# A change to a kernel

A Trainium2 kernel in raw Bass. Each change is traced through the code before it is run; then its result is given, and at the end why.

## The inputs

From the reference program:

~~~python
kernel_name = 'mk_adaln_ffn_d1_seqx_r4_26e5df'
_drawn_inputs = setup_inputs
def setup_inputs(seed: int=0):
    np.random.seed(seed)
    _w = jnp.asarray
    def _rec_inputs():
        import jax
        import jax.numpy as jnp
        _rk = jax.random.key(seed)
        x = -7.109e-05 + 0.9999 * jax.random.normal(jax.random.fold_in(_rk, 1), (128, 64, 1024), jnp.float32)
        _lenS = 64 - jax.random.randint(jax.random.fold_in(_rk, 7), (128,), 0, max(1, 64 // 4) + 1, jnp.int32)
        _lenS2 = 64 - jax.random.randint(jax.random.fold_in(_rk, 8), (128,), 0, max(1, 64 // 4) + 1, jnp.int32)
        itok_B_0_15 = jax.random.randint(jax.random.fold_in(_rk, 11), (128,), 0, 16, jnp.int32)
        return (x, itok_B_0_15)
    x, itok_B_0_15 = _rec_inputs()
    def _L0_cond_setup():
        import jax, jax.numpy as jnp
        import numpy as np
        B, C, T = (64, 64, 1024)
        S, D = (16, 64)
        key = jax.random.key(seed)
        k1, k2, k3 = jax.random.split(key, 3)
        x = jax.random.normal(k1, (B, C, T), dtype=jnp.float32)
        condition = jax.random.randint(k2, (B,), 0, S, dtype=jnp.int64)
        bound = float(np.sqrt(6.0 / C))
        weights = jax.random.uniform(k3, (S, C, D), dtype=jnp.float32, minval=-bound, maxval=bound)
        return {'x': x, 'condition': condition, 'weights': weights}
    _L0_cond_all = _L0_cond_setup()
    _L0_cond_in = {k: v for k, v in _L0_cond_all.items() if k in ('weights',)}
    del _L0_cond_all
    def _L0_ffn_setup():
        import jax, jax.numpy as jnp
        import numpy as np
        BATCH, TOK, DIM, OUT = (4, 512, 1024, 1024)
        E, R, TOP_K = (8, 16, 2)
        SCALING = 16.0 / R
        key = jax.random.key(seed)
        ks = jax.random.split(key, 6)
        return {'x': jax.random.normal(ks[0], (BATCH, TOK, DIM), dtype=jnp.float32), 'W_base': jax.random.normal(ks[1], (OUT, DIM), dtype=jnp.float32) / np.sqrt(DIM), 'b_base': jax.random.normal(ks[2], (OUT,), dtype=jnp.float32) * 0.01, 'W_gate': jax.random.normal(ks[3], (E, DIM), dtype=jnp.float32) * 0.01, 'A': jax.random.normal(ks[4], (E, R, DIM), dtype=jnp.float32) / np.sqrt(DIM), 'B': jax.random.normal(ks[5], (OUT, OUT // OUT * R * 0 + R), dtype=jnp.float32)[None].repeat(E, 0) * 0.0 + jax.random.normal(ks[5], (E, OUT, R), dtype=jnp.float32) * 0.02}
    _L0_ffn_all = _L0_ffn_setup()
    _L0_ffn_in = {k: v for k, v in _L0_ffn_all.items() if k in ('W_base', 'b_base', 'W_gate', 'A', 'B')}
    del _L0_ffn_all
    return {'x': x, 'itok_B_0_15': itok_B_0_15, 'L0_cond_weights': _L0_cond_in['weights'], 'L0_ffn_W_base': _L0_ffn_in['W_base'], 'L0_ffn_b_base': _L0_ffn_in['b_base'], 'L0_ffn_W_gate': _L0_ffn_in['W_gate'], 'L0_ffn_A': _L0_ffn_in['A'], 'L0_ffn_B': _L0_ffn_in['B']}
def setup_inputs(seed=0):
    import zlib
    import numpy as np
    out = dict(_drawn_inputs(seed))
    spreads = {}
    factors = {'L0_ffn_b_base': 8.0}
    for name, (base, spread) in spreads.items():
        noise = np.random.default_rng([zlib.crc32(name.encode()), seed]).standard_normal(out[name].shape)
        drawn = base * np.exp(spread * noise) if base else spread * noise
        out[name] = jnp.asarray(drawn.astype(out[name].dtype))
    for name, factor in factors.items():
        out[name] = (out[name] * factor).astype(out[name].dtype)
    return out
~~~

## The kernel

This version passes the check below. Parts that the changes do not touch are left out, as marked.

~~~python
from contextlib import ExitStack
import concourse.bass as bass
from concourse import mybir
F32 = mybir.dt.float32
F32R = mybir.dt.float32r
I32 = mybir.dt.int32
U32 = mybir.dt.uint32
BF16 = mybir.dt.bfloat16
ALU = mybir.AluOpType
ACT = mybir.ActivationFunctionType
P = 128
BANK = 512
BASE_COLS = [312, 448, 264]
L, Q, R = 0, 1, 2
B11, B21, B22, NT4, T1, T2, T3 = range(7)
A11, A12, A21, A22 = range(4)
WARM_UP = 10
def adaln_ffn(nc, x, x_t, cond, cond_w, w_t, b_t, b_base, out):
    ROWS, T = x.shape
    C, S, D = cond_w.shape
    ER, O = b_t.shape
    COLS = w_t.shape[1]
    HG = COLS - O
# ... lines 24 to 26 left out
    KT = T // P
    KH = KT // 2
    PAIRS = TILES // 2
    width = [n + HG * (c == L) for c, n in enumerate(BASE_COLS)]
# ... lines 31 to 34 left out
    NS = width[Q]
    assert C == D == P // 2 and ER == P and E == 8 and sum(BASE_COLS) == O and width[L] == NS <= BANK
    with ExitStack() as ctx:
        def sb(name, shape, dt=F32):
            return ctx.enter_context(nc.sbuf_tensor(name, shape, dt))
        def shared(name, other, shape):
            with nc.sbuf_tensor(name, shape, F32) as whole:
# ... lines 42 to 52 left out
        r_hi = sb("r_hi", [P, KT, width[R]], F32R)
        r_raw, r_lo = shared("r_raw", "r_lo", [P, KT, width[R]])
# ... lines 55 to 59 left out
        raw = [sb(f"raw{j}", [P, KH, P]) for j in range(4)]
        a_hi = [sb(f"a_hi{j}", [P, KH, P], F32R) for j in range(4)]
        a_lo = [sb(f"a_lo{j}", [P, KH, P], F32R) for j in range(4)]
# ... lines 63 to 67 left out
        z_sum, z_lo = zip(*[shared(f"z_sum{t}", f"z_lo{t}", [P, COLS]) for t in range(2)])
# ... lines 69 to 80 left out
        ps_1 = psum("ps_1")
        ps_6 = psum("ps_6")
        ps_5 = psum("ps_5")
        ps_r = psum("ps_r")
# ... lines 85 to 88 left out
        s2_hi, s2_lo, s2 = s_hi[S2_AT], s_lo[S2_AT], s_sum[S2_AT]
        s3_hi, s3_lo, s3 = s_hi[S3_AT], s_lo[S3_AT], s_sum[S3_AT]
        s1_hi, s1_lo, s1 = s_hi[S1_AT], s_lo[S1_AT], s_sum[S1_AT]
# ... lines 92 to 96 left out
        s_w_in = {g: [sem(f"w{g}_in{h}") for h in range(2)] for g in ("B11", "B21", "B12", "B22")}
# ... lines 98 to 106 left out
        s_r_lo = sem("r_lo_made")
        s_b_hi = sem("b_hi_made")
        s_b_lo = sem("b_lo_made")
        s_w0_hi = {g: sem(f"{g}_hi_made") for g in ("B11", "B21", "B12", "B22")}
        s_w0_lo = {g: sem(f"{g}_lo_made") for g in ("B11", "B21", "B12", "B22")}
        s_t_sum = {t: sem(f"T{t}_summed") for t in (1, 2, 3, 4)}
        s_t_hi = {t: sem(f"T{t}_hi_made") for t in (1, 2, 3, 4)}
        s_t_lo = {t: sem(f"T{t}_lo_made") for t in (1, 2, 3, 4)}
        s_raw_in = [sem(f"raw{j}_in") for j in range(4)]
        s_a_hi = [sem(f"a{j}_hi_ready") for j in range(4)]
        s_a_lo = [sem(f"a{j}_lo_ready") for j in range(4)]
        s_s_sum = {j: sem(f"S{j}_summed") for j in (1, 2, 3, 4)}
        s_s_hi = {j: sem(f"S{j}_hi_ready") for j in (1, 2, 3, 4)}
        s_s_lo = {j: sem(f"S{j}_lo_ready") for j in (1, 2, 3, 4)}
        s_p = {j: sem(f"P{j}_summed") for j in (1, 2, 3, 4, 5, 6, 7)}
        s_r_sum = [sem(f"zR{t}_summed") for t in range(2)]
        s_q_half = sem("pair0_zaQ_half")
        s_p1_out = sem("P1_copied")
        s_u2 = sem("P1_P6_added")
        s_u3 = sem("P1_P6_P7_added")
        s_z_sum = {(t, c): sem(f"z{t}{c}_added") for t, c in ((0, Q), (1, L), (1, Q))}
        s_z_hi = [[sem(f"z{t}{c}_hi_ready") for c in range(3)] for t in range(2)]
        s_z_lo = [[sem(f"z{t}{c}_lo_ready") for c in range(3)] for t in range(2)]
# ... lines 130 to 135 left out
        s_mixed = [[sem(f"mixed{t}{c}") for c in range(3)] for t in range(2)]
# ... lines 137 to 148 left out
        s_hwt_lo = sem("hwt_lo_ready")
# ... lines 150 to 152 left out
        def cols(c):
            return slice(at[c], at[c] + width[c])
# ... lines 155 to 160 left out
        def pairs(engine, first, step):
            first()
            with engine.Fori(2, PAIRS - 1) as p:
                step(p, False)
            step(PAIRS - 1, True)
        block = ctx.enter_context(nc.Block())
        @block.sync
        def _(sp):
            w_src = w_t.rearrange("(k p) n -> p k n", p=P)
            home = {"B11": (T1, 0, L), "B21": (NT4, 1, L), "B12": (T3, 0, Q), "B22": (T2, 1, Q)}
            def load_w(g):
                at_g, half, c = home[g]
                for h in range(2):
                    sp.dma_start(w_sum[:, at_g, ks(h), :],
                                 w_src[:, half * KH + 2 * h:half * KH + 2 * h + 2, cols(c)]).then_inc(s_w_in[g][h], 16)
            def load_r(j):
                sp.dma_start(r_raw[:, ks(j), :], w_src[:, ks(j), cols(R)]).then_inc(s_r_in[j], 16)
            def load_raw(p, j):
                tile, half = 2 * p + j // 2, j % 2
                src = x_t[tile] if isinstance(tile, int) else \
                    x_t[bass.ds(tile, 1)].rearrange("a p k r -> (a p) k r")
                sp.dma_start(raw[j][:], src[:, half * KH:(half + 1) * KH, :]).then_inc(s_raw_in[j], 16)
            def load_x(p, t):
                sp.dma_start(o_sb[t][:], x[bass.ds((2 * p + t) * P, P), :]).then_inc(s_x_in[t], 16)
            def store(p, t):
                sp.wait_ge(s_out[t][(Q, R)[t]], p + 1)
# ... lines 187 to 199 stand in the diff
            load_w("B12")
            load_w("B22")
            for j in (A11, A21, A22):
                sp.wait_ge(s_a_lo[j], 1)
                load_raw(1, j)
            for c in range(3):
                sp.dma_start(bias[:, at[c]:at[c] + BASE_COLS[c]],
                             b_base[:, base(c)].to_broadcast([P, BASE_COLS[c]])).then_inc(s_bias_in, 16)
            sp.dma_start(b_raw[:], b_t).then_inc(s_b_in, 16)
            load_x(0, 0)
            sp.wait_ge(s_a_lo[A12], 1)
            load_raw(1, A12)
            load_x(0, 1)
            def step(p, last, first=False):
# ... lines 214 to 220 stand in the diff
                if not last:
                    sp.wait_ge(s_a_lo[A21], p + 1)
                    load_raw(p + 1, A21)
                    sp.wait_ge(s_a_lo[A22], p + 1)
# ... lines 225 to 232 stand in the diff
                load_x(p, 1)
            pairs(sp, lambda: step(1, False, True), step)
            for t, c in ((0, L), (0, R), (0, Q), (1, L), (1, Q), (1, R)):
                sp.wait_ge(s_out[t][c], PAIRS)
                sp.dma_start(out[(TILES - 2 + t) * P:(TILES - 1 + t) * P, base(c)], o_sb[t][:, base(c)])\
                    .then_inc(s_stored[t], 16)
            sp.wait_ge(s_stored[0], 16 * (PAIRS + 2))
            sp.wait_ge(s_stored[1], 16 * (PAIRS + 2))
        @block.gpsimd
        def _(pool):
# ... lines 243 to 247 left out
            pool.wait_ge(s_mix_clear, 3)
            pool.affine_select(out=ident[:], in_=ident[:], compare_op=ALU.not_equal, fill=1.0, base=0,
                               pattern=[[-1, P]], channel_multiplier=1).then_inc(s_ident, 1)
            def a_rest(p, j):
# ... lines 252 to 258 stand in the diff
                pool.wait_ge(s_raw_in[A22], 16 * p + 16)
                if not early:
# ... lines 261 to 267 stand in the diff
                                   ALU.subtract).then_inc(s_s_sum[2], 1)
            def sum_s3(p, early=False):
                pool.wait_ge(s_raw_in[A11], 16 * p + 16)
                pool.wait_ge(s_raw_in[A21], 16 * p + 16)
                if not early:
# ... lines 273 to 279 stand in the diff
                for b in range(2):
                    c = pool.value_load(cond_sb[0:1, bass.ds(p * 4 + t * 2 + b, 1)], min_val=0, max_val=S - 1)
                    part = slice(b * C, (b + 1) * C)
                    if b == 1:
                        pool.wait_ge(s_mix_half[t], p + 1)
                    pool.tensor_copy(mix[t][part, :, b * D:(b + 1) * D],
# ... lines 286 to 292 stand in the diff
            for t in range(2):
                fetch_mix(0, t)
            def prepare(p):
                a_rest(p, A11)
                a_rest(p, A12)
                sum_s3(p)
                sum_s1(p)
                s_rest(p, 3, s3[:], s3_hi, s3_lo)
                sum_s2(p)
# ... lines 302 to 316 stand in the diff
                pool.wait_ge(s_mixed[0][Q], p)
                fetch_mix(p, 0)
                pool.wait_ge(s_mixed[1][R], p)
                fetch_mix(p, 1)
# ... lines 321 to 327 stand in the diff
            act.wait_ge(s_one, 1)
            act.activation(e[:], one[:, 0:1], ACT.Exp).then_inc(s_warm, 1)
            def a_top(p, j):
# ... lines 331 to 337 stand in the diff
                act.copy(r_hi[:, ks(j), :], r_raw[:, ks(j), :]).then_inc(s_r_hi, 1)
            def w_top(g, to, at_g, h):
                act.wait_ge(s_w_in[g][h], 16)
                act.copy(w_hi[:, to, ks(h), :], w_sum[:, at_g, ks(h), :]).then_inc(s_w0_hi[g], 1)
            def t_top(t, at_g):
                act.wait_ge(s_t_sum[t], 1)
                act.copy(w_hi[:, at_g], w_sum[:, at_g]).then_inc(s_t_hi[t], 1)
# ... lines 345 to 351 stand in the diff
                    act.wait_ge(s_out[1 - t][c], p + t)
                act.copy(ps_out[c][:, 0:width[c]], bias[:, cols(c)]).then_inc(s_seed[c], 1)
            def exps(i):
                act.wait_ge(s_top, i + 1)
                act.activation(e[:], top[:, 0:1], ACT.Exp, bias=top[:, 1:2], scale=-1.0).then_inc(s_e, 1)
            def hwt_top(i):
                act.wait_ge(s_hwt, i + 1)
# ... lines 359 to 378 stand in the diff
                w_top("B12", T3, T3, h)
            act.wait_ge(s_p[2], 1)
            z_top(0, L, ps_1[:, 0:NS])
            w_top("B22", B22, T2, 0)
            act.wait_ge(s_p[4], 1)
            z_top(1, L, ps_6[:, 0:NS])
            w_top("B22", B22, T2, 1)
# ... lines 386 to 388 left out
            seed(0, 0, L, True)
            seed(0, 0, R, True)
            seed(0, 0, Q, True)
            t_top(1, T1)
# ... lines 393 to 402 stand in the diff
            a_top(1, A12)
            act.wait_ge(s_p[5], 1)
            z_top(1, Q, ps_r[:, 0:NS])
# ... lines 406 to 448 stand in the diff
                act.wait_ge(s_p[1], p + 1)
                act.copy(z_sum[1][:, cols(L)], ps_1[:, 0:NS]).then_inc(s_p1_out, 1)
                hwt_top(2 * p - 1)
                act.wait_ge(s_p[6], p + 1)
                sum_top(p, 4, raw[A12][:], s2_hi)
                act.wait_ge(s_p[2], p + 1)
                z_top(0, L, ps_1[:, 0:NS])
                seed(p, 0, L)
                act.wait_ge(s_r_sum[0], p + 1)
                z_top(0, R, ps_r[:, 0:width[R]])
                seed(p, 0, R)
                seed(p, 0, Q)
                if not last:
                    a_top(p + 1, A11)
                exps(2 * p)
                if not last:
                    a_top(p + 1, A12)
                    sum_top(p + 1, 3, s3[:], s3_hi)
# ... lines 467 to 480 left out
                act.wait_ge(s_r_sum[1], p + 1)
# ... lines 482 to 488 left out
            act.wait_ge(s_r_sum[1], PAIRS)
            z_top(1, R, ps_r[:, 0:width[R]])
        @block.vector
        def _(dve):
# ... lines 493 to 495 left out
            def r_rest(j):
                dve.wait_ge(s_r_hi, j + 1)
                dve.tensor_tensor(r_lo[:, ks(j), :], r_raw[:, ks(j), :], as_f32(r_hi[:, ks(j), :]),
                                  ALU.subtract).then_inc(s_r_lo, 1)
            def w_rest(g, hi, lo, at_g, h):
                dve.wait_ge(s_w0_hi[g], h + 1)
                dve.tensor_tensor(w_target(lo)[:, ks(h), :], w_sum[:, at_g, ks(h), :],
                                  as_f32(w_hi[:, hi, ks(h), :]), ALU.subtract).then_inc(s_w0_lo[g], 1)
# ... lines 504 to 508 left out
            def t_rest(t, at_g):
                dve.wait_ge(s_t_hi[t], 1)
                dve.tensor_tensor(w_lo[:, at_g], w_sum[:, at_g], as_f32(w_hi[:, at_g]),
                                  ALU.subtract).then_inc(s_t_lo[t], 1)
            def z_rest(p, t, c, whole):
                dve.wait_ge(s_z_hi[t][c], p + 1)
                dve.tensor_tensor(z_lo[t][:, cols(c)], whole, as_f32(z_hi[t][:, cols(c)]),
                                  ALU.subtract).then_inc(s_z_lo[t][c], 1)
            def added_rest(p, t, c):
                z_rest(p, t, c, z_sum[t][:, cols(c)])
            def add(bank, other, to):
                return dve.tensor_tensor(to, bank[:, 0:NS], other, ALU.add)
            p1 = z_sum[1][:, cols(L)]
            u2 = z_sum[0][:, cols(Q)]
            u3 = z_sum[1][:, cols(Q)]
            def hwt_rest(i):
                dve.wait_ge(s_hwt_hi, i + 1)
                dve.tensor_tensor(hwt_lo[:], ps_hwt[:, 0:P], as_f32(hwt_hi[:]), ALU.subtract).then_inc(s_hwt_lo, 1)
            def output(p, t, c):
                dve.wait_ge(s_x_in[t], 16 * p + 16)
                dve.wait_ge(s_out_mm[t][c], p + 1)
                dve.tensor_tensor(o_sb[t][:, base(c)], ps_out[c][:, 0:BASE_COLS[c]], o_sb[t][:, base(c)],
                                  ALU.add).then_inc(s_out[t][c], 1)
            def rank_experts(p, t):
                i = 2 * p + t
                h, logits = ps_out[L][:, H_AT:L_AT], ps_out[L][:, L_AT:L_AT + E]
                dve.wait_ge(s_mixed[t][L], p + 1)
                dve.tensor_copy(h_sb[:, 0:ER // 2], h[:, 0:ER // 2]).then_inc(s_h, 1)
                dve.max(top[:], logits).then_inc(s_top, 1)
                dve.wait_ge(s_top, i + 1)
                dve.tensor_copy(h_sb[:, ER // 2:], h[:, ER // 2:]).then_inc(s_h, 1)
                dve.max_index(top_at[:], top[:], logits).then_inc(s_top_at, 1)
                dve.wait_ge(s_top_at, i + 1)
                for eq, j in ((eq0[:], 0), (ps_eq1, 1)):
                    dve.tensor_tensor(eq, ps_expert, top_at[:, j:j + 1].to_broadcast([P, E]),
                                      ALU.is_equal).then_inc(s_eq, 1)
            def weigh_experts(p, t):
                i = 2 * p + t
                dve.wait_ge(s_e, i + 1)
                dve.tensor_scalar(den[:], e[:], 1.0, None, ALU.add).then_inc(s_den, 1)
                dve.wait_ge(s_eq, 2 * i + 2)
                dve.scalar_tensor_tensor(ps_route, ps_eq1, e[:], eq0[:],
                                         ALU.mult, ALU.add).then_inc(s_route, 1)
                dve.wait_ge(s_den, i + 1)
                dve.reciprocal(e_inv[:], den[:]).then_inc(s_e_inv, 1)
                dve.wait_ge(s_h, 2 * i + 2)
                dve.wait_ge(s_route, i + 1)
                dve.wait_ge(s_e_inv, i + 1)
                dve.scalar_tensor_tensor(hw[:].rearrange("p (e r) -> p e r", e=E),
# ... lines 558 to 571 stand in the diff
            dve.tensor_tensor(table[:, :, 1, :], table_raw[:], as_f32(table[:, :, 0, :]),
                              ALU.subtract).then_inc(s_table_lo, 1)
            z_rest(0, 0, L, ps_1[:, 0:NS])
            w_rest("B22", B22, B22, T2, 0)
            z_rest(0, 1, L, ps_6[:, 0:NS])
            w_rest("B22", B22, B22, T2, 1)
            dve.wait_ge(s_iota, 1)
            dve.tensor_copy(ps_expert, expert[:]).then_inc(s_expert, 1)
            dve.wait_ge(s_w0_lo["B11"], 2)
            t_sum(1, T1, T3, T1)
            dve.wait_ge(s_w0_lo["B12"], 2)
            t_sum(3, T3, T2, T3)
            dve.wait_ge(s_expert, 1)
            rank_experts(0, 0)
            weigh_experts(0, 0)
            dve.wait_ge(s_b_hi, 1)
            dve.tensor_tensor(b_lo[:], b_raw[:], as_f32(b_hi[:]), ALU.subtract).then_inc(s_b_lo, 1)
            hwt_rest(0)
            z_rest(0, 0, Q, ps_5[:, 0:NS])
            output(0, 0, L)
            z_rest(0, 1, Q, ps_r[:, 0:NS])
            output(0, 0, R)
            output(0, 0, Q)
            dve.wait_ge(s_t_sum[1], 1)
            dve.wait_ge(s_t_sum[3], 1)
            dve.wait_ge(s_w0_lo["B22"], 2)
            t_sum(2, T2, T2, T1)
            rank_experts(0, 1)
            weigh_experts(0, 1)
            dve.wait_ge(s_t_sum[2], 1)
# ... lines 602 to 646 stand in the diff
                output(p - 1, 1, L)
                z_rest(p, 0, L, ps_1[:, 0:NS])
                output(p - 1, 1, Q)
                output(p - 1, 1, R)
                z_rest(p, 0, R, ps_r[:, 0:width[R]])
                rank_experts(p, 0)
                dve.wait_ge(s_p[7], p + 1)
# ... lines 654 to 660 stand in the diff
                add(ps_6, p1, p1).then_inc(s_z_sum[1, L], 1)
# ... lines 662 to 668 stand in the diff
                output(p, 0, R)
                rank_experts(p, 1)
                if last:
                    weigh_experts(p, 1)
                    output(p, 0, Q)
                    return
                z_rest(p, 1, R, ps_r[:, 0:width[R]])
                output(p, 0, Q)
                weigh_experts(p, 1)
            pairs(dve, first, step)
            hwt_rest(TILES - 1)
            z_rest(PAIRS - 1, 1, R, ps_r[:, 0:width[R]])
            for c in (L, Q, R):
                output(PAIRS - 1, 1, c)
        @block.tensor
        def _(pe):
            def product(bank, hi, lo, u_hi, u_lo, opens, closes, goes_on=False, halfway=None):
                for k in range(KH):
                    if k == KH // 2 and halfway:
                        halfway()
                    for q, (a, w) in enumerate(((hi, u_hi), (hi, u_lo), (lo, u_hi))):
                        mm = pe.matmul(bank[:, 0:w.shape[-1]], a[:, k, :], w[:, k, :],
# ... lines 691 to 693 left out
            def strassen(bank, hi, lo, g, opens, halfway=None):
                return product(bank, hi, lo, w_hi[:, g], w_lo[:, g], opens, True, not opens, halfway)
            def plain_r(bank, t, half, opens, closes):
                part = slice(half * KH, (half + 1) * KH)
                return product(bank, a_hi[2 * t + half], a_lo[2 * t + half], r_hi[:, part], r_lo[:, part],
                               opens, closes)
            def mix_chunk(p, t, c):
                pe.wait_ge(s_z_lo[t][c], p + 1)
                pe.wait_ge(s_mix[t], p + 1)
                pe.wait_ge(s_seed[c], 2 * p + t + 1)
                for q, (m, z) in enumerate(((0, z_hi), (0, z_lo), (1, z_hi))):
                    mm = pe.matmul(ps_out[c][:, 0:width[c]], mix[t][:, m, :], z[t][:, cols(c)],
                                   start=False, stop=(q == 2), skip_group_check=True)
                mm.then_inc(s_mixed[t][c], 1)
            def turn_hw(i):
                pe.wait_ge(s_hw, i + 1)
                pe.transpose(ps_hwt[:, 0:P], hw[:], ident[:]).then_inc(s_hwt, 1)
            def lora(t, c):
                for q, (h, b) in enumerate(((hwt_hi, b_hi), (hwt_hi, b_lo), (hwt_lo, b_hi))):
                    mm = pe.matmul(ps_out[c][:, 0:BASE_COLS[c]], h[:], b[:, base(c)], start=False,
                                   stop=(q == 2), skip_group_check=True)
                mm.then_inc(s_out_mm[t][c], 1)
# ... lines 716 to 732 stand in the diff
                              "B12": (w_hi[:, T3], w_hi[:, T2]), "B22": (w_hi[:, B22], w_lo[:, B22])}[g]
                a = 2 * t + half
                for k in range(KH):
                    if k == KH // 2 and halfway:
                        halfway()
                    if k % 2 == 0:
                        pe.wait_ge(s_w0_lo[g], k // 2 + 1)
                    for q, (u, v) in enumerate(((a_hi, u_hi), (a_hi, u_lo), (a_lo, u_hi))):
                        mm = pe.matmul(bank[:, 0:NS], u[a][:, k, :], v[:, k, :],
# ... lines 742 to 753 stand in the diff
            first_q(ps_5, 0, 0, "B12").then_inc(s_q_half, 1)
            pe.wait_ge(s_z_lo[0][R], 1)
            first_q(ps_r, 1, 0, "B12").then_inc(s_p[7], 1)
            mix_chunk(0, 0, L)
            first_q(ps_5, 0, 1, "B22").then_inc(s_p[3], 1)
            mix_chunk(0, 0, R)
            pe.wait_ge(s_ident, 1)
            first_q(ps_r, 1, 1, "B22", lambda: turn_hw(0)).then_inc(s_p[5], 1)
            pe.wait_ge(s_b_lo, 1)
            pe.wait_ge(s_hwt_lo, 1)
            lora(0, L)
            lora(0, R)
            mix_chunk(0, 0, Q)
            lora(0, Q)
# ... lines 768 to 823 stand in the diff
                lora(1, L)
                lora(1, Q)
                lora(1, R)
# ... lines 827 to 843 stand in the diff
                lora(0, R)
                pe.wait_ge(s_a_lo[A21], p + 1)
                plain_r(ps_r, 1, 0, True, False)
                mix_chunk(p, 1, L)
                if not last:
                    plain_r(ps_r, 1, 1, False, True).then_inc(s_r_sum[1], 1)
                mix_chunk(p, 0, Q)
                lora(0, Q)
            pairs(pe, first, step)
            p = PAIRS - 1
            plain_r(ps_r, 1, 1, False, True).then_inc(s_r_sum[1], 1)
            turn_hw(2 * p + 1)
            mix_chunk(p, 1, Q)
            pe.wait_ge(s_hwt_lo, 2 * p + 2)
            lora(1, L)
            lora(1, Q)
            mix_chunk(p, 1, R)
# ... lines 861 to 890 left out
~~~

## The check

Each version is built for the chip and then run in the instruction-level simulator with its race detector on. The run must end, and the outputs must be finite and agree with the reference within bounds. A version can fail by a data race, a semaphore race, a deadlock, NaN or inf, wrong values, a read of memory that it has not written, or a refusal by the build. The simulator fills memory that was never written with NaN and refuses most reads of bytes that still belong to an earlier tile. The race detector takes semaphore waits and drains, with what follows from them, as order. Queue order serves between TensorE's matmuls and transposes, except in the row-tile case below; on another engine it does not order a compute instruction's write after an earlier compute instruction's read, whatever the distance. It also counts as data races, when nothing orders them, two engines on one PSUM bank and 32-partition quadrant, reads included; two matmuls from different row tiles of one tiling mode into one bank and quadrant; and two Pool instructions in which different Q7 cores both read or both write the same 16 partitions, the cores being counted from each operand's start partition. A wait on an engine's compute instruction covers its earlier compute instructions. Most reads of SBUF or PSUM bytes last written under another tensor's name are refused, padding included.

## Change 1, to the kernel above

~~~diff
--- before.py
+++ after.py
@@ -187,13 +187,13 @@
                 sp.dma_start(out[bass.ds((2 * p + t) * P, P), :], o_sb[t][:]).then_inc(s_stored[t], 16)
             load_raw(0, A11)
             load_r(0)
+            load_raw(0, A21)
             load_r(1)
+            load_w("B11")
             load_raw(0, A12)
+            load_raw(0, A22)
             load_r(2)
             load_r(3)
-            load_raw(0, A21)
-            load_raw(0, A22)
-            load_w("B11")
             load_w("B21")
             for b in range(2):
                 sp.dma_start(table_raw[b * C:(b + 1) * C], cond_w).then_inc(s_table_in, 16)
@@ -214,7 +214,7 @@
                 if first:
                     sp.wait_ge(s_a_lo[A11], 2)
                 elif not last:
-                    sp.wait_ge(s_s_sum[2], p)
+                    sp.wait_ge(s_s_sum[2], p - 1)
                 if not last:
                     load_raw(p + 1, A11)
                 store(p - 1, 0)
@@ -225,8 +225,11 @@
                     load_raw(p + 1, A22)
                 sp.wait_ge(s_stored[0], 16 * p)
                 load_x(p, 0)
+                if first:
+                    sp.wait_ge(s_a_lo[A12], 2)
+                elif not last:
+                    sp.wait_ge(s_s_lo[4], p - 1)
                 if not last:
-                    sp.wait_ge(s_s_lo[4], p)
                     load_raw(p + 1, A12)
                 store(p - 1, 1)
                 sp.wait_ge(s_stored[1], 16 * p)
@@ -252,7 +255,7 @@
                 pool.wait_ge(s_a_hi[j], p + 1)
                 pool.tensor_tensor(a_lo[j][:], raw[j][:], as_f32(a_hi[j][:]), ALU.subtract).then_inc(s_a_lo[j], 1)
             def s_rest(p, j, whole, hi, lo):
-                pool.wait_ge(s_s_hi[j], p)
+                pool.wait_ge(s_s_hi[j], p - 1)
                 pool.tensor_tensor(lo[:], whole, as_f32(hi[:]), ALU.subtract).then_inc(s_s_lo[j], 1)
             def sum_s1(p, early=False):
                 pool.wait_ge(s_raw_in[A21], 16 * p + 16)
@@ -261,7 +264,7 @@
                     pool.wait_ge(s_p[5], p)
                 pool.tensor_tensor(s1[:], raw[A21][:], raw[A22][:], ALU.add).then_inc(s_s_sum[1], 1)
             def sum_s2(p, early=False):
-                pool.wait_ge(s_s_sum[1], p)
+                pool.wait_ge(s_s_sum[1], p - 1)
                 if not early:
                     pool.wait_ge(s_p[3], p)
                 pool.tensor_tensor(s2[:], s1[:], raw[A11][:],
@@ -273,7 +276,7 @@
                     pool.wait_ge(s_p[7], p)
                 pool.tensor_tensor(s3[:], raw[A11][:], raw[A21][:], ALU.subtract).then_inc(s_s_sum[3], 1)
             def sum_s4(p):
-                pool.wait_ge(s_s_sum[2], p)
+                pool.wait_ge(s_s_sum[2], p - 1)
                 pool.wait_ge(s_a_lo[A12], p + 1)
                 pool.tensor_tensor(raw[A12][:], raw[A12][:], s2[:], ALU.subtract).then_inc(s_s_sum[4], 1)
             def fetch_mix(p, t):
@@ -286,7 +289,7 @@
                                      table[part, bass.ds(c, 1), :, :].rearrange("p a h d -> p (a h) d"))\
                         .then_inc((s_mix_half, s_mix)[b][t], 1)
                 pool.wait_ge(s_mix[t], p + 1)
-            for j in (A11, A12, A21, A22):
+            for j in (A11, A21, A12, A22):
                 a_rest(0, j)
             pool.wait_ge(s_cond_in, 16)
             pool.wait_ge(s_table_lo, 1)
@@ -302,15 +305,24 @@
                 sum_s4(p)
                 s_rest(p, 2, s2[:], s2_hi, s2_lo)
                 s_rest(p, 1, s1[:], s1_hi, s1_lo)
-            sum_s3(1, True)
-            sum_s1(1, True)
-            sum_s2(1, True)
             a_rest(1, A11)
             a_rest(1, A12)
-            sum_s4(1)
-            s_rest(1, 3, s3[:], s3_hi, s3_lo)
-            s_rest(1, 1, s1[:], s1_hi, s1_lo)
-            s_rest(1, 2, s2[:], s2_hi, s2_lo)
+            a_rest(1, A21)
+            a_rest(1, A22)
+            def first():
+                pool.wait_ge(s_mixed[0][Q], 1)
+                fetch_mix(1, 0)
+                pool.wait_ge(s_mixed[1][R], 1)
+                fetch_mix(1, 1)
+                sum_s3(2, True)
+                sum_s1(2, True)
+                a_rest(2, A11)
+                a_rest(2, A12)
+                sum_s2(2, True)
+                sum_s4(2)
+                s_rest(2, 3, s3[:], s3_hi, s3_lo)
+                s_rest(2, 2, s2[:], s2_hi, s2_lo)
+                s_rest(2, 1, s1[:], s1_hi, s1_lo)
             def step(p, last):
                 a_rest(p, A21)
                 a_rest(p, A22)
@@ -321,7 +333,7 @@
                 s_rest(p, 4, raw[A12][:], s2_hi, s2_lo)
                 if not last:
                     prepare(p + 1)
-            pairs(pool, lambda: step(1, False), step)
+            pairs(pool, first, step)
         @block.scalar
         def _(act):
             act.dma_start(cond_sb[:], cond).then_inc(s_cond_in, 16)
@@ -331,7 +343,7 @@
                 act.wait_ge(s_raw_in[j], 16 * p + 16)
                 act.copy(a_hi[j][:], raw[j][:]).then_inc(s_a_hi[j], 1)
             def sum_top(p, j, whole, hi):
-                act.wait_ge(s_s_sum[j], p)
+                act.wait_ge(s_s_sum[j], p - 1)
                 act.copy(hi[:], whole).then_inc(s_s_hi[j], 1)
             def r_top(j):
                 act.wait_ge(s_r_in[j], 16)
@@ -345,7 +357,7 @@
             def z_top(t, c, whole):
                 act.copy(z_hi[t][:, cols(c)], whole).then_inc(s_z_hi[t][c], 1)
             def added_top(p, t, c):
-                act.wait_ge(s_z_sum[t, c], p)
+                act.wait_ge(s_z_sum[t, c], p - 1)
                 z_top(t, c, z_sum[t][:, cols(c)])
             def seed(p, t, c, first=False):
                 if not first:
@@ -359,20 +371,20 @@
                 act.copy(hwt_hi[:], ps_hwt[:, 0:P]).then_inc(s_hwt_hi, 1)
             a_top(0, A11)
             r_top(0)
+            a_top(0, A21)
             r_top(1)
+            for h in range(2):
+                w_top("B11", B11, T1, h)
             a_top(0, A12)
+            a_top(0, A22)
             r_top(2)
             r_top(3)
-            a_top(0, A21)
-            a_top(0, A22)
+            for h in range(2):
+                w_top("B21", B21, NT4, h)
             act.wait_ge(s_r_sum[0], 1)
             z_top(0, R, ps_r[:, 0:width[R]])
-            for h in range(2):
-                w_top("B11", B11, T1, h)
             act.wait_ge(s_r_sum[1], 1)
             z_top(1, R, ps_5[:, 0:width[R]])
-            for h in range(2):
-                w_top("B21", B21, NT4, h)
             act.wait_ge(s_table_in, 32)
             act.copy(table[:, :, 0, :], table_raw[:]).then_inc(s_table_hi, 1)
             for h in range(2):
@@ -393,10 +405,8 @@
             exps(0)
             act.wait_ge(s_b_in, 16)
             act.copy(b_hi[:], b_raw[:]).then_inc(s_b_hi, 1)
-            sum_top(1, 3, s3[:], s3_hi)
             act.wait_ge(s_q_half, 1)
             a_top(1, A11)
-            sum_top(1, 1, s1[:], s1_hi)
             hwt_top(0)
             act.wait_ge(s_p[3], 1)
             z_top(0, Q, ps_5[:, 0:NS])
@@ -406,43 +416,42 @@
             seed(0, 1, L)
             seed(0, 1, R)
             seed(0, 1, Q)
-            sum_top(1, 2, s2[:], s2_hi)
             act.wait_ge(s_p[7], 1)
             a_top(1, A21)
             a_top(1, A22)
             exps(1)
             def first():
-                act.wait_ge(s_p[1], 2)
-                act.copy(z_sum[1][:, cols(L)], ps_1[:, 0:NS]).then_inc(s_p1_out, 1)
-                t_top(2, T2)
-                hwt_top(1)
-                t_top(3, T3)
                 act.wait_ge(s_p[2], 2)
                 z_top(0, L, ps_1[:, 0:NS])
+                hwt_top(1)
                 t_top(4, NT4)
                 seed(1, 0, L)
+                seed(1, 0, Q)
+                seed(1, 0, R)
+                act.wait_ge(s_p[7], 2)
+                t_top(2, T2)
+                exps(2)
+                act.wait_ge(s_p[3], 2)
+                z_top(0, Q, ps_6[:, 0:NS])
+                t_top(3, T3)
                 act.wait_ge(s_r_sum[0], 2)
                 z_top(0, R, ps_r[:, 0:width[R]])
-                seed(1, 0, Q)
-                seed(1, 0, R)
-                act.wait_ge(s_p[6], 2)
-                sum_top(1, 4, raw[A12][:], s2_hi)
+                hwt_top(2)
                 a_top(2, A11)
-                exps(2)
                 a_top(2, A12)
-                added_top(1, 1, Q)
+                act.wait_ge(s_p[5], 2)
+                z_top(1, Q, ps_5[:, 0:NS])
                 sum_top(2, 3, s3[:], s3_hi)
+                sum_top(2, 2, s2[:], s2_hi)
                 sum_top(2, 1, s1[:], s1_hi)
-                added_top(1, 1, L)
-                hwt_top(2)
-                added_top(1, 0, Q)
                 seed(1, 1, L)
-                sum_top(2, 2, s2[:], s2_hi)
-                exps(3)
+                act.wait_ge(s_p[4], 2)
+                z_top(1, L, ps_1[:, 0:NS])
+                seed(1, 1, R)
+                seed(1, 1, Q)
                 act.wait_ge(s_r_sum[1], 2)
                 z_top(1, R, ps_r[:, 0:width[R]])
-                seed(1, 1, R)
-                seed(1, 1, Q)
+                exps(3)
                 a_top(2, A21)
                 a_top(2, A22)
             def step(p, last):
@@ -558,14 +567,16 @@
                                          h_sb[:].rearrange("p (e r) -> p e r", e=E), e_inv[:],
                                          ps_route.unsqueeze(2).to_broadcast([P, E, RANK]),
                                          ALU.mult, ALU.mult).then_inc(s_hw, 1)
-            for j in range(4):
+            for j in range(2):
                 r_rest(j)
             for h in range(2):
                 w_rest("B11", B11, B11, T1, h)
+            for j in range(2, 4):
+                r_rest(j)
+            for h in range(2):
+                w_rest("B21", B21, B21, NT4, h)
             z_rest(0, 0, R, ps_r[:, 0:width[R]])
             z_rest(0, 1, R, ps_5[:, 0:width[R]])
-            for h in range(2):
-                w_rest("B21", B21, B21, NT4, h)
             for h in range(2):
                 w_rest("B12", T3, None, T3, h)
             dve.wait_ge(s_table_hi, 1)
@@ -602,45 +613,30 @@
             dve.wait_ge(s_w0_lo["B21"], 2)
             t_sum(4, NT4, NT4, T2)
             def first():
+                t_rest(1, T1)
+                z_rest(1, 0, L, ps_1[:, 0:NS])
                 hwt_rest(1)
-                z_rest(1, 0, L, ps_1[:, 0:NS])
-                output(0, 1, L)
+                for c in (L, Q, R):
+                    output(0, 1, c)
+                rank_experts(1, 0)
+                weigh_experts(1, 0)
+                z_rest(1, 0, Q, ps_6[:, 0:NS])
                 dve.wait_ge(s_t_sum[4], 1)
                 t_rest(2, T2)
-                output(0, 1, Q)
-                output(0, 1, R)
-                t_rest(1, T1)
                 z_rest(1, 0, R, ps_r[:, 0:width[R]])
+                hwt_rest(2)
                 dve.wait_ge(s_t_sum[3], 1)
                 t_rest(3, T3)
-                rank_experts(1, 0)
-                dve.wait_ge(s_p1_out, 1)
-                dve.wait_ge(s_p[6], 2)
-                add(ps_6, p1, u2).then_inc(s_u2, 1)
-                weigh_experts(1, 0)
+                z_rest(1, 1, Q, ps_5[:, 0:NS])
+                for c in (L, R, Q):
+                    output(1, 0, c)
                 t_rest(4, NT4)
-                dve.wait_ge(s_p[7], 2)
-                add(ps_6, p1, u3).then_inc(s_u3, 1)
-                dve.wait_ge(s_p[5], 2)
-                dve.wait_ge(s_u3, 1)
-                add(ps_5, u3, u3).then_inc(s_z_sum[1, Q], 1)
-                added_rest(1, 1, Q)
-                dve.wait_ge(s_p[4], 2)
-                add(ps_6, p1, p1).then_inc(s_z_sum[1, L], 1)
-                added_rest(1, 1, L)
-                hwt_rest(2)
-                dve.wait_ge(s_p[3], 2)
-                dve.wait_ge(s_u2, 1)
-                add(ps_5, u2, u2).then_inc(s_z_sum[0, Q], 1)
-                output(1, 0, L)
-                added_rest(1, 0, Q)
-                output(1, 0, R)
+                z_rest(1, 1, L, ps_1[:, 0:NS])
+                z_rest(1, 1, R, ps_r[:, 0:width[R]])
                 rank_experts(1, 1)
-                z_rest(1, 1, R, ps_r[:, 0:width[R]])
-                output(1, 0, Q)
                 weigh_experts(1, 1)
             def step(p, last):
-                dve.wait_ge(s_p1_out, p)
+                dve.wait_ge(s_p1_out, p - 1)
                 dve.wait_ge(s_p[6], p + 1)
                 add(ps_6, p1, u2).then_inc(s_u2, 1)
                 hwt_rest(2 * p - 1)
@@ -654,7 +650,7 @@
                 add(ps_6, p1, u3).then_inc(s_u3, 1)
                 weigh_experts(p, 0)
                 dve.wait_ge(s_p[5], p + 1)
-                dve.wait_ge(s_u3, p)
+                dve.wait_ge(s_u3, p - 1)
                 add(ps_5, u3, u3).then_inc(s_z_sum[1, Q], 1)
                 added_rest(p, 1, Q)
                 dve.wait_ge(s_p[4], p + 1)
@@ -662,7 +658,7 @@
                 added_rest(p, 1, L)
                 hwt_rest(2 * p)
                 dve.wait_ge(s_p[3], p + 1)
-                dve.wait_ge(s_u2, p)
+                dve.wait_ge(s_u2, p - 1)
                 add(ps_5, u2, u2).then_inc(s_z_sum[0, Q], 1)
                 output(p, 0, L)
                 added_rest(p, 0, Q)
@@ -716,17 +712,17 @@
             pe.wait_ge(s_zeros, 1)
             for j in range(WARM_UP):
                 pe.matmul(ps_out[j % 3][:], zeros[:, 0:P], zeros[:], start=True, stop=True).then_inc(s_opened, 1)
-            def first_r(bank, t, half):
-                pe.wait_ge(s_a_lo[2 * t + half], 1)
-                for j in range(2):
-                    piece = 2 * half + j
-                    if t == 0:
-                        pe.wait_ge(s_r_lo, piece + 1)
-                    for k in range(2 * j, 2 * j + 2):
-                        a, w = 2 * t + half, half * KH + k
-                        for q, (u, v) in enumerate(((a_hi, r_hi), (a_hi, r_lo), (a_lo, r_hi))):
-                            mm = pe.matmul(bank[:, 0:width[R]], u[a][:, k, :], v[:, w, :],
-                                           start=(w == 0 and q == 0), stop=(w == KT - 1 and q == 2))
+            def first_r(bank, t, piece):
+                half, j = piece // 2, piece % 2
+                if j == 0:
+                    pe.wait_ge(s_a_lo[2 * t + half], 1)
+                if t == 0:
+                    pe.wait_ge(s_r_lo, piece + 1)
+                for k in range(2 * j, 2 * j + 2):
+                    a, w = 2 * t + half, half * KH + k
+                    for q, (u, v) in enumerate(((a_hi, r_hi), (a_hi, r_lo), (a_lo, r_hi))):
+                        mm = pe.matmul(bank[:, 0:width[R]], u[a][:, k, :], v[:, w, :],
+                                       start=(w == 0 and q == 0), stop=(w == KT - 1 and q == 2))
                 return mm
             def first_q(bank, t, half, g, halfway=None):
                 u_hi, u_lo = {"B11": (w_hi[:, B11], w_lo[:, B11]), "B21": (w_hi[:, B21], w_lo[:, B21]),
@@ -742,12 +738,15 @@
                                        start=(half == 0 and k == 0 and q == 0),
                                        stop=(half == 1 and k == KH - 1 and q == 2))
                 return mm
-            first_r(ps_r, 0, 0)
-            first_r(ps_r, 0, 1).then_inc(s_r_sum[0], 1)
-            first_r(ps_5, 1, 0)
-            first_r(ps_5, 1, 1).then_inc(s_r_sum[1], 1)
+            for piece in range(2):
+                first_r(ps_r, 0, piece)
+                first_r(ps_5, 1, piece)
             first_q(ps_1, 0, 0, "B11").then_inc(s_p[1], 1)
             first_q(ps_6, 1, 0, "B11").then_inc(s_p[6], 1)
+            first_r(ps_r, 0, 2)
+            first_r(ps_5, 1, 2)
+            first_r(ps_r, 0, 3).then_inc(s_r_sum[0], 1)
+            first_r(ps_5, 1, 3).then_inc(s_r_sum[1], 1)
             first_q(ps_1, 0, 1, "B21").then_inc(s_p[2], 1)
             first_q(ps_6, 1, 1, "B21").then_inc(s_p[4], 1)
             pe.wait_ge(s_z_lo[1][R], 1)
@@ -768,56 +767,47 @@
             mix_chunk(0, 1, L)
             def first():
                 pe.wait_ge(s_a_lo[A11], 2)
-                strassen(ps_1, a_hi[A11], a_lo[A11], B11, True).then_inc(s_p[1], 1)
+                first_q(ps_1, 0, 0, "B11").then_inc(s_p[1], 1)
                 mix_chunk(0, 1, Q)
                 mix_chunk(0, 1, R)
-                pe.wait_ge(s_p1_out, 1)
                 pe.wait_ge(s_a_lo[A12], 2)
-                strassen(ps_1, a_hi[A12], a_lo[A12], B21, False).then_inc(s_p[2], 1)
+                first_q(ps_1, 0, 1, "B21").then_inc(s_p[2], 1)
                 turn_hw(1)
+                first_q(ps_6, 0, 0, "B12")
+                pe.wait_ge(s_hwt_lo, 2)
+                for c in (L, Q, R):
+                    lora(1, c)
+                pe.wait_ge(s_a_lo[A21], 2)
+                first_q(ps_5, 1, 0, "B12").then_inc(s_p[7], 1)
+                mix_chunk(1, 0, L)
+                first_q(ps_6, 0, 1, "B22").then_inc(s_p[3], 1)
                 plain_r(ps_r, 0, 0, True, False)
-                pe.wait_ge(s_hwt_lo, 2)
-                lora(1, L)
-                lora(1, Q)
-                lora(1, R)
                 plain_r(ps_r, 0, 1, False, True).then_inc(s_r_sum[0], 1)
-                mix_chunk(1, 0, L)
-                pe.wait_ge(s_t_lo[2], 1)
-                pe.wait_ge(s_s_lo[2], 1)
-                strassen(ps_6, s2_hi, s2_lo, T2, True).then_inc(s_p[6], 1)
+                turn_hw(2)
+                mix_chunk(1, 0, Q)
+                pe.wait_ge(s_a_lo[A22], 2)
+                first_q(ps_5, 1, 1, "B22").then_inc(s_p[5], 1)
                 mix_chunk(1, 0, R)
-                pe.wait_ge(s_t_lo[1], 1)
-                pe.wait_ge(s_s_lo[1], 1)
-                strassen(ps_5, s1_hi, s1_lo, T1, True).then_inc(s_p[5], 1)
-                pe.wait_ge(s_t_lo[3], 1)
-                pe.wait_ge(s_s_lo[3], 1)
-                pe.wait_ge(s_u2, 1)
-                strassen(ps_6, s3_hi, s3_lo, T3, False).then_inc(s_p[7], 1)
-                pe.wait_ge(s_a_lo[A21], 2)
+                pe.wait_ge(s_hwt_lo, 3)
+                for c in (L, R, Q):
+                    lora(0, c)
+                first_q(ps_1, 1, 0, "B11").then_inc(s_p[6], 1)
+                first_q(ps_1, 1, 1, "B21").then_inc(s_p[4], 1)
+                pe.wait_ge(s_z_lo[0][R], 2)
                 plain_r(ps_r, 1, 0, True, False)
-                pe.wait_ge(s_t_lo[4], 1)
-                pe.wait_ge(s_a_lo[A22], 2)
-                pe.wait_ge(s_u3, 1)
-                strassen(ps_6, a_hi[A22], a_lo[A22], NT4, False).then_inc(s_p[4], 1)
-                pe.wait_ge(s_s_lo[4], 1)
-                pe.wait_ge(s_z_sum[1, Q], 1)
-                strassen(ps_5, s2_hi, s2_lo, B22, False, lambda: turn_hw(2)).then_inc(s_p[3], 1)
-                pe.wait_ge(s_hwt_lo, 3)
-                lora(0, L)
-                lora(0, R)
                 plain_r(ps_r, 1, 1, False, True).then_inc(s_r_sum[1], 1)
                 mix_chunk(1, 1, L)
-                mix_chunk(1, 0, Q)
-                lora(0, Q)
+                for t in (1, 2, 3, 4):
+                    pe.wait_ge(s_t_lo[t], 1)
             def step(p, last):
                 pe.wait_ge(s_a_lo[A11], p + 1)
                 strassen(ps_1, a_hi[A11], a_lo[A11], B11, True).then_inc(s_p[1], 1)
                 mix_chunk(p - 1, 1, Q)
                 mix_chunk(p - 1, 1, R)
-                pe.wait_ge(s_s_lo[2], p)
+                pe.wait_ge(s_s_lo[2], p - 1)
                 strassen(ps_6, s2_hi, s2_lo, T2, True).then_inc(s_p[6], 1)
                 turn_hw(2 * p - 1)
-                pe.wait_ge(s_p1_out, p)
+                pe.wait_ge(s_p1_out, p - 1)
                 pe.wait_ge(s_a_lo[A12], p + 1)
                 strassen(ps_1, a_hi[A12], a_lo[A12], B21, False).then_inc(s_p[2], 1)
                 pe.wait_ge(s_hwt_lo, 2 * p)
@@ -827,17 +817,17 @@
                 plain_r(ps_r, 0, 0, True, False)
                 plain_r(ps_r, 0, 1, False, True).then_inc(s_r_sum[0], 1)
                 mix_chunk(p, 0, L)
-                pe.wait_ge(s_s_lo[3], p)
-                pe.wait_ge(s_u2, p)
+                pe.wait_ge(s_s_lo[3], p - 1)
+                pe.wait_ge(s_u2, p - 1)
                 strassen(ps_6, s3_hi, s3_lo, T3, False).then_inc(s_p[7], 1)
-                pe.wait_ge(s_s_lo[1], p)
+                pe.wait_ge(s_s_lo[1], p - 1)
                 strassen(ps_5, s1_hi, s1_lo, T1, True).then_inc(s_p[5], 1)
                 mix_chunk(p, 0, R)
                 pe.wait_ge(s_a_lo[A22], p + 1)
-                pe.wait_ge(s_u3, p)
+                pe.wait_ge(s_u3, p - 1)
                 strassen(ps_6, a_hi[A22], a_lo[A22], NT4, False).then_inc(s_p[4], 1)
-                pe.wait_ge(s_s_lo[4], p)
-                pe.wait_ge(s_z_sum[1, Q], p)
+                pe.wait_ge(s_s_lo[4], p - 1)
+                pe.wait_ge(s_z_sum[1, Q], p - 1)
                 strassen(ps_5, s2_hi, s2_lo, B22, False, lambda: turn_hw(2 * p)).then_inc(s_p[3], 1)
                 pe.wait_ge(s_hwt_lo, 2 * p + 1)
                 lora(0, L)
~~~

### Trace

1. Hunks in order.
 - SP load order: A11, r0, A21, r1, B11, A12, A22, r2, r3, B21. It touches `raw`, `r_raw` and `w_sum`.
 - SP step: `s_s_sum[2]` and `s_s_lo[4]` waits become `p - 1`, with an `s_a_lo[A12]` wait for the first trip.
 - Pool: S waits use `p - 1`, `a_rest(0, ..)` is reordered, and a new `first` covers pair 1 and prepares pair 2.
 - ACT: `sum_top` and `added_top` use `p - 1`; the preamble is reordered, `first` is rewritten, and pair-1 S tops are dropped.
 - DVE: preamble reordered, `first` rewritten, step waits `p - 1`.
 - PE: `first_r` runs by piece, `first` uses plain `first_q` on ps_1, ps_6 and ps_5, and step waits become `p - 1`.

2. Preamble. Pieces 0 and 1 open ps_r and ps_5, and B11 then fills ps_1 and ps_6. Is each operand waited for? `first_r(ps_r, 0, 0)` waits for `s_a_lo[A11]` and `first_r(ps_5, 1, 0)` for A21, before `first_q` reads them. Piece 2 waits for A12 and A22 before the B21 products. `s_r_lo` is waited at 1 to 4. SP, ACT and DVE each supply A11, r0, A21, r1, B11, A12, A22, r2, r3, B21 without needing a later PE result. The four open groups lie in four banks, and each start is only at `w == 0` or `k == 0`, so no start clears another group's bits.

3. Counts. In pair 1 PE raises p1, p2, p7, p3, p5, p6, p4 and both `s_r_sum`, once each, so all stand at 2 and `p + 1` waits still fit at p=2. `s_p1_out`, `s_u2`, `s_u3`, `s_z_sum`, `s_s_sum`, `s_s_hi` and `s_s_lo` are not raised in pair 1. At p=2 the waits ask for 1. At p=16 they ask for 15, and at the last p=31 for 30. ACT and DVE each make six z parts in pair 1, so `s_z_hi` and `s_z_lo` reach 2.

4. Weights. B12 lives in `w_hi[:, T3]` and `w_hi[:, T2]`, which `t_top(3, T3)` and `t_top(2, T2)` overwrite. Can pair 1 still be reading them? Its B12 products are `first_q(ps_6, 0, 0, "B12")` and `first_q(ps_5, 1, 0, "B12")`; the second raises p7. ACT waits `s_p[7], 2` before `t_top(2, T2)`, and T3 follows. `w_hi[:, NT4]` and T1 are no B operand.
 The `t_rest` writes may share bytes with `w_sum`. T1 follows the preamble's wait on `s_t_sum[2]`, T2 the wait on `s_t_sum[4]`, T3 the waits on sums 1 and 3. PE closes `first` with waits on all four `s_t_lo`.

5. Pair-1 PSUM reuse.
 - ps_1 start: pair-0 `z_rest(0, 0, L)` was awaited by `mix_chunk(0, 0, L)`.
 - ps_6: by `mix_chunk(0, 1, L)`.
 - ps_5: by `mix_chunk(0, 0, Q)`.
 - ps_r: by `mix_chunk(0, 1, Q)`.
 - Second use of ps_1: `mix_chunk(1, 0, L)` waited `s_z_lo[0][L]` at 2.
 - Second use of ps_r: `pe.wait_ge(s_z_lo[0][R], 2)`.
 - Pair 2: ps_1 follows `mix_chunk(1, 1, L)`, ps_6 follows `mix_chunk(1, 0, Q)`, and ps_5 and ps_r follow the two mixes that open the step.
 Each z_rest waits for its z_top, so ACT and DVE do not read one bank together.

6. A tiles. `a_top(2, A11)` and `a_top(2, A12)` follow `s_r_sum[0], 2`, which comes after the products on ps_1, ps_6 and ps_r that read them. A21 and A22 follow `s_r_sum[1], 2`, after all their pair-1 reads. Pool's lo writes wait for those hi writes.

7. Raw tiles. At p=1 SP reloads A11 and A12 after `s_a_lo` reaches 2. That covers the ACT reads too, and pair 1 has no S sums. At p=2, `s_s_sum[2]` at 1 comes after `a_rest(2, A11)` and `sum_s3(2)`. `s_s_lo[4]` at 1 covers the ACT copy of `raw[A12]` through `s_s_hi[4]`. A21 waits for `a_rest(2, A21)`, after both sums. Every reload is ordered after its readers.

8. Mix order. Pair 1 now issues `mix_chunk(1, 0, Q)` before `mix_chunk(1, 0, R)`, while Pool at p=2 refills `mix[0]` after only `s_mixed[0][Q], 2`. Can the refill overtake the R chunk? Pool first runs `a_rest(2, A21)`, which waits `s_a_hi[A21]` at 3. ACT's `a_top(2, A21)` follows `act.wait_ge(s_r_sum[1], 2)`, raised by a PE matmul issued after the R chunk. PE matmuls finish in program order, as the Trainium skill's TensorE page states, and the wait covers earlier instructions, so the refill is ordered.

9. Deadlock run of pair 1.
 - PE reaches p2; ACT makes z(0,L) and, after `turn_hw(1)`, hwt 1. DVE finishes `hwt_rest(1)`, and PE does three loras.
 - DVE outputs L, Q, R; ACT seeds L, Q, R. PE raises p7 and mixes L. DVE ranks, ACT runs `exps(2)`, DVE weighs.
 - PE raises p3 and `s_r_sum[0]`, then `turn_hw(2)` finds `s_hw` at 3. DVE gives z(0,Q) and z(0,R), and PE reaches p5 and the loras.
 - ACT's S tops wait on Pool, which needs only pair-2 loads and `s_mixed[1][R]` at 1. SP issues those loads after `s_a_lo` at 2, and all but A11's after the outputs of (0,0) too.
 - `seed(1, 1, L)` needs `output(1, 0, L)`, which follows `z_rest(1, 1, Q)`. p4 then releases z(1,L), and the last mix L releases rank and `exps(3)`.
 No cycle appears.

10. Same-engine overwrites. `h_sb`, `eq0` and `hw` are rewritten in `rank_experts(1, 1)` and its weigh after `s_mixed[1][L], 2`. That PE chunk follows `turn_hw(2)`, which waited `s_hw` at 3, so the earlier DVE reads are covered. Rank of (1,0) is covered alike through `turn_hw(1)`. `hwt_lo` is rewritten only after `turn_hw(1)` and again after `turn_hw(2)`, each behind the old loras.
 ps_hwt, ps_eq1, ps_expert and ps_route are declared in left-out lines; turn, hwt_rest, rank and weigh still alternate strictly for each tile.

11. z_sum and z_lo share bytes. In step 2 ACT writes `z_sum[1]` part L after p1 at 3, which PE raises after `mix_chunk(1, 1, L)`. u2 waits for p6 at 3 and u3 for p7 at 3, both after the mixes of those Q parts. Reads of z_sum follow writes under that name. The `True` flags on the pair-2 sums skip waits for earlier S products, and pair 1 has none.

12. Outputs. (0,1) ends with R and (1,0) ends with Q, which are the columns that `store` waits for. Pool's `s_rest(2, 2)` after `sum_s4(2)` has the order of `prepare`; whether s2 shares bytes with s2_lo is in left-out lines.

13. Nothing found fails. The riskiest new access is the refill of `mix[0]` at p=2 after the Q-before-R order, closed by `act.wait_ge(s_r_sum[1], 2)` ahead of `a_top(2, A21)`. Next is the B12 overwrite, closed by `act.wait_ge(s_p[7], 2)`. The forecast is a pass, with some doubt left for the hidden aliases.

Verdict before the run: it passes the check (chance of passing: 84 in 100).

### Result

The version passed the check.

## Why change 1 passed

A near version failed with a data race:

~~~text
RaceCondition: Single-core race (core 0)
READ(raw0) without proper synchronization with prior op WRITE(raw0) that updates raw0_in to 64, but this READ only waited on raw0_in >= 48. The prior op is SDMA packets on HWDGE queue of SP (qSPDynamicHW) engines 0,1,2,3,4,5,6,7,8,9,10,11,12,13,14,15 (#36 on engine 0).
Prior Instruction I-116 :  SP DMACopy out=[dt.float32@raw0_set:[[512, 128], [1, 512]], R64[SP_bcreg0_lo:SP_bcreg0_hi]] in=[dt.float32@in_x_t_set:R[SP_tmp_114][[1024, 128], [1, 512]], R64[SP_bcreg0_lo:SP_bcreg0_hi]] queue=qSPDynamicHW mode=Copy oob_is_err=True cce_op=AluOpType.bypass single_packet=False ant_dge_precooked=True  update:S[raw0_in]+=16
[cut]
~~~

From that version to this one:

~~~diff
--- before.py
+++ after.py
@@ -317,7 +317,7 @@
                 sum_s3(2, True)
                 sum_s1(2, True)
-                sum_s2(2, True)
                 a_rest(2, A11)
                 a_rest(2, A12)
+                sum_s2(2, True)
                 sum_s4(2)
                 s_rest(2, 3, s3[:], s3_hi, s3_lo)
~~~

The tightest place is the reload of `raw[A11]` for pair 3. At p=2 SP issues `load_raw(p + 1, A11)` after only `sp.wait_ge(s_s_sum[2], p - 1)`, that is `s_s_sum[2]` at 1. No `s_a_lo[A11]` wait stands there; the `first` branch has one only at p=1. The reload is safe only if every pair-2 reader of `raw[A11]` comes before the Pool increment in `sum_s2(2, True)`.

In the new Pool `first`, `sum_s3(2, True)` and `a_rest(2, A11)` stand ahead of `sum_s2(2, True)`. `a_rest` waits for `s_a_hi[A11]` at 3, so ACT's copy in `a_top(2, A11)` is covered too. By the check's rule, a wait on an engine's compute instruction covers its earlier compute instructions.

The near version issued `sum_s2(2, True)` before `a_rest(2, A11)`. Its increment let SP write pair 3 into `raw0` with the pair-2 split still to read it. The message fits: `raw0_in` at 64 is the fourth load (4 × 16), while the read had waited for 48, pair 2's count. The reader is not named; likely it is the copy in `a_top(2, A11)` or the subtract in `a_rest(2, A11)`, both unordered there. The loop's `prepare` already keeps `a_rest(p, A11)` before `sum_s2(p)`. On a chip (not run), such a reload could replace the bytes before the split reads them.

The trace in hindsight. The forecast was right. Step 7 decided it: "`s_s_sum[2]` at 1 comes after `a_rest(2, A11)` and `sum_s3(2)`" is exactly the order the near version lacked, and step 6 gives the link to ACT. Step 13 ranked the `mix[0]` refill and the B12 overwrite as riskiest and did not name the reload.

Step 2 is false in "SP, ACT and DVE each supply A11, r0, A21, r1, B11, A12, A22, r2, r3, B21": DVE supplies no A tile, only r0, r1, B11, r2, r3, B21. Pool's `a_rest` makes the A low parts, in the order A11, A21, A12, A22. Step 9 is false in "which needs only pair-2 loads and `s_mixed[1][R]` at 1": `sum_s2(2, True)` stands behind `a_rest(2, A11)` and `a_rest(2, A12)`, so the S2 top also needs `s_a_hi[A11]` and `s_a_hi[A12]` at 3. ACT issues those two copies before its S tops, so no cycle follows.

The pass shows, for the simulator, that no fault follows from step 12's s2 and s2_lo, step 10's left-out PSUM declarations or step 4's "may share bytes"; it does not show which of these tensors share bytes.

To carry over. When a hand-written first trip replaces a loop body and a buffer's reload waits on one compute instruction's semaphore, check that in the new order every compute reader of the buffer on that instruction's engine is issued before it, and that every other reader is awaited before it.
